# A change to a kernel

A Trainium2 kernel in raw Bass. Each change is traced through the code before it is run; then its result is given, and at the end why.

## The inputs

From the reference program:

~~~python
kernel_name = 'mk_gnn_resnorm_d4_gnn_r8_2a2450'
~~~

The reference program's inputs, by name, type and shape:

~~~text
x: float32 [3750, 128]
src: int32 [123750]
dst: int32 [123750]
edge_attr_10: float32 [123750, 10]
edge_attr_4: float32 [123750, 4]
edge_type_32: int32 [123750]
edge_weight: float32 [123750]
edge_weight1: float32 [123750, 1]
node_vec1: float32 [3750, 1]
L0_gnn_basis1: float32 [8, 128, 128]
L0_gnn_coeff1: float32 [32, 8]
L0_gnn_bias1: float32 [128]
L0_gnn_basis2: float32 [8, 128, 128]
L0_gnn_coeff2: float32 [32, 8]
L0_gnn_bias2: float32 [128]
L1_gnn_weight: float32 [128, 128]
L1_gnn_bias: float32 [128]
L2_gnn_W1: float32 [128, 128]
L2_gnn_as1: float32 [8, 16]
L2_gnn_ad1: float32 [8, 16]
L2_gnn_b1: float32 [128]
L2_gnn_W2: float32 [128, 128]
L2_gnn_as2: float32 [8, 16]
L2_gnn_ad2: float32 [8, 16]
L2_gnn_b2: float32 [128]
L3_gnn_W_sc0: float32 [32, 32]
L3_gnn_W_sc1: float32 [32, 32]
L3_gnn_W_l10: float32 [32, 32]
L3_gnn_W_l11: float32 [32, 32]
L3_gnn_W_l20: float32 [64, 32]
L3_gnn_W_l21: float32 [64, 32]
L3_gnn_W_fc1: float32 [10, 100]
L3_gnn_W_fc2: float32 [100, 128]
~~~

## The kernel

This version passes the check below. Parts that the changes do not touch are left out, as marked.

~~~python
from contextlib import ExitStack, contextmanager
import math
import concourse.bass as bass
from concourse import mybir
F32 = mybir.dt.float32
BF16 = mybir.dt.bfloat16
F16 = mybir.dt.float16
I32 = mybir.dt.int32
ALU = mybir.AluOpType
ACT = mybir.ActivationFunctionType
AX_X = mybir.AxisListType.X
DVE_ENGINE = mybir.EngineType.DVE
P = 128
N, E, D = 3750, 123750, 128
REL, BASES = 32, 8
HEADS, CH = 8, 16
# ... lines 17 to 21 left out
SLOT_BUFS = 16
PHASES = 3
GRPS = -(-(N + E) // (P * SLOT_BUFS * PHASES)) * PHASES
TILES = SLOT_BUFS * GRPS
SLOTS = TILES * P
SB = 8
# ... lines 28 to 34 left out
REC = 20
R_SRC, R_TAB, R_DST, R_W, R_W1, R_START, R_EA, R_LEN = 0, 1, 2, 3, 4, 5, 6, 10
FIRSTS = -(-TILES // P)
UNIT = 3
# ... lines 39 to 42 left out
PIECE = TILES // PIECES
assert PIECE * PIECES == TILES
TABLE_WIDTH = D + 2 * HEADS
USED = -(-(N + E) // P)
WHOLE = USED // (SLOT_BUFS * PHASES) * PHASES
USED_GRPS = -(-USED // SLOT_BUFS)
LAST_TILES = USED - (USED_GRPS - 1) * SLOT_BUFS
assert 4 < LAST_TILES <= 8 and USED_GRPS - WHOLE == PHASES
# ... lines 51 to 56 stand in the diff
    def __init__(self, sem):
        self.sem, self.base = sem, 0
    def at(self, n):
        return self.base + n
    def passed(self, n):
        self.base += n
class Env:
    def __init__(self, nc, ctx):
        self.nc, self.ctx, self.signals, self.scope = nc, ctx, {}, 0
    def sig(self, name):
        if name not in self.signals:
            self.signals[name] = Signal(self.nc.alloc_semaphore(name=f"{name}_{self.scope}"))
        return self.signals[name]
    @contextmanager
    def own_signals(self):
        held = set(self.signals)
# ... lines 73 to 77 left out
    def keep(self, name, shape, dt, ctx=None):
        t = (ctx or self.ctx).enter_context(self.nc.sbuf_tensor(name, shape, dt))
        return t
def stage_memory(nc, ctx, tag):
    def sb(name, shape, dt):
        return ctx.enter_context(nc.sbuf_tensor(f"{tag}_{name}", shape, dt))
    def ps(name, shape, dt):
        return ctx.enter_context(nc.psum_tensor(f"{tag}_{name}", shape, dt))
    return sb, ps
def over_columns(ap, count):
    return ap.unsqueeze(2).to_broadcast([ap.shape[0], ap.shape[1], count])
def over_rows(ap, count):
    return ap.unsqueeze(1).to_broadcast([ap.shape[0], count, ap.shape[1]])
def setup(env, inp, till_sorted):
    nc = env.nc
    env.ident = env.keep("ident", [P, P], F32)
    env.ident_bf = env.keep("ident_bf", [P, P], BF16)
    env.iota_bf = env.keep("iota_bf", [P, P], BF16)
    env.iota_row = env.keep("iota_row", [P, P], F32)
    env.above = env.keep("above", [P, P], F32)
    env.below = env.keep("below", [P, P], F32)
    env.ones = env.keep("ones", [P, P], F32)
    env.tile_mask = env.keep("tile_mask", [P, SLOT_BUFS], F32)
    env.head_mask = env.keep("head_mask", [P, HEADS], F32)
    env.head_sel = env.keep("head_sel", [P, HEADS], F32)
    env.head_sel_t = env.keep("head_sel_t", [HEADS, P], F32)
    env.head_rows = env.keep("head_rows", [P, P], F32)
    env.tile_sel = env.keep("tile_sel", [P, SLOT_BUFS], F32)
    env.other_tile = env.keep("other_tile", [P, SLOT_BUFS], F32)
    env.first_idx = env.keep("first_idx", [P, FIRSTS], I32)
    env.x = env.keep("x", [P, BLKS + 1, D], F32)
    env.stats = env.keep("stats", [P, BLKS, 6], F32)
    env.mean = env.keep("mean", [P, BLKS], F32)
    env.spread = env.keep("spread", [P, BLKS], F32)
    env.rstd = env.keep("rstd", [P, BLKS], F32)
    env.shift = env.keep("shift", [P, BLKS], F32)
    env.eps = env.keep("eps", [P, 1], F32)
# ... lines 115 to 117 left out
    with ExitStack() as ctx:
        sb, ps = stage_memory(nc, ctx, "setup")
# ... lines 120 to 148 left out
        def _(dve):
            dve.memset(dst[96:P, TAIL:], N).then_inc(zeroed.sem, 1)
# ... lines 151 to 163 left out
        def _(pe):
            pe.wait_ge(consts.sem, 3)
            pe.transpose(pt[0:HEADS, 0:P], env.head_sel[:, :], env.ident[:, :]).then_inc(sel_t.sem, 1)
        @block.sync
        def _(sp):
# ... lines 169 to 173 left out
            sp.dma_start(env.x[0:LAST, BLKS - 1, :], inp["x"][(BLKS - 1) * P:N, :]).then_inc(x_in.sem, 16)
# ... lines 175 to 188 left out
        sb, ps = stage_memory(nc, ctx, "sort")
# ... lines 190 to 206 left out
def count_edges(env, inp, dst, records, layers, lo_rows, parts):
# ... lines 208 to 217 left out
    with ExitStack() as ctx:
        sb, ps = stage_memory(nc, ctx, "count")
# ... lines 220 to 231 left out
        ident = sb("ident", [P, P], F16)
# ... lines 233 to 242 left out
        turn_ps = ps("turn", [P, 1024], F16)
        cnt = ps("cnt", [P, 512], F32)
        sums = ps("sums", [P, 512], F32)
# ... lines 246 to 251 left out
        def _(sp):
# ... lines 253 to 263 left out
            for half in range(halves):
                for k, (frm, coeff) in enumerate(layers):
                    part = half * len(layers) + k
                    own = slice(part * BASES, (part + 1) * BASES)
# ... lines 268 to 280 left out
            rows = records.rearrange("(p q) k -> p q k", p=P)
# ... lines 282 to 396 left out
def place_edges(env, records, lo_rows, weights_dram, table, parts):
# ... lines 398 to 407 left out
    with ExitStack() as ctx:
        sb, ps = stage_memory(nc, ctx, "place")
# ... lines 410 to 412 left out
        earlier = sb("earlier", [P, 2, SB, P], F16)
# ... lines 414 to 420 left out
        rows = sb("rows", [P, row_bufs, SB], I32)
# ... lines 422 to 425 left out
        own = [ps(f"own{j}", [P, SB, 64], F32) for j in range(2)]
        out_ps = [ps(f"out{j}", [P, cols], F32) for j in range(2)]
        fixed = ps("fixed", [P, 512], F32)
        digits, above, lane = fixed[:, 0:P], fixed[:, P:2 * P], fixed[:, 2 * P:2 * P + 1]
        turn_ps = ps("turn", [P, 512], F32)
# ... lines 431 to 585 left out
            def keep(n):
                act.wait_ge(s["table_made"], n + 1)
                if n < mixes:
                    group, at = n // 2, n % 2 * cols
                    if group >= 2 and n % 2 == 0:
                        act.wait_ge(mix_stored[group % 2], 16 * HALVES * (group // 2))
                    act.copy(mixed[:, group % 2, at:at + cols], out_ps[n % 2][:, :]).then_inc(s["table_out"], 1)
                    return
                n -= mixes
                half, at = n // 4, n % 4 * cols
                if half == 2 and n % 4 == 0:
                    for h in range(2):
                        act.wait_ge(mix_stored[h], 16 * HALVES * groups // 2)
                if half >= 3 and n % 4 == 0:
                    act.wait_ge(stored[half % 3], 16 * (half // 3))
                act.copy(made[half % 3][:, at:at + cols], out_ps[n % 2][:, :]).then_inc(s["table_out"], 1)
                if n % chunks == 0 and n // chunks + 1 < BLKS:
                    keep_x(n // chunks + 1)
# ... lines 604 to 643 left out
    def keep(name, shape):
        return env.keep(name, shape, F32)
    env.rel_bias = keep("rel_bias", [P, 1])
    env.gcn_w = keep("gcn_w", [P, D])
    env.gcn_bias = keep("gcn_bias", [P, D])
    env.gat_w = [keep(f"gat_w{k}", [P, TABLE_WIDTH]) for k in range(2)]
    env.gat_bias1 = keep("gat_bias1", [P, 1])
    env.gat_bias2 = keep("gat_bias2", [P, D])
    env.attr = keep("attr", [P, BLKS])
    env.wy = keep("wy", [P, D])
    env.w_out = keep("w_out", [P, 4, D])
    env.fc1 = keep("fc1", [8 * LEN, 8, HID])
    env.w2 = keep("w2", [HID, D + 2 * MUL])
class ReloadAndPrepare(Beside):
    WEIGHTS_AT, X_AT, X_STEP = 140, 90, 4
    def __init__(self, env, inp, records, weights_dram, weights, acc):
        self.env, self.inp, self.records, self.weights_dram, self.weights, self.acc = env, inp, records, weights_dram, weights, acc
    def memory(self, sb, ps):
        env = self.env
        self.rec = self.acc[:, 1, 0:3 * PIECE * REC].rearrange("p (j q k) -> p j q k", j=3, k=REC)
# ... lines 664 to 671 left out
        self.turn_ps = ps("turn", [P, 512], F32)
        self.small_ps = self.turn_ps
# ... lines 674 to 677 left out
    def sync(self, sp):
        env, inp, s = self.env, self.inp, self.s
        rows = self.records.rearrange("(p q) k -> p q k", p=P)
        for c in range(PIECES):
# ... lines 682 to 684 left out
            sp.dma_start(self.rec[:, c % 3, :, :], rows[:, c * PIECE:(c + 1) * PIECE, :]).then_inc(self.got[c % 3], 16)
# ... lines 686 to 719 left out
    def act(self, act):
        env, s = self.env, self.s
        def weigh(c):
            own = slice(c * PIECE, (c + 1) * PIECE)
# ... lines 724 to 726 left out
            act.copy(env.start[:, own], self.rec[:, c % 3, :, R_START]).then_inc(s["weighed"], 1)
# ... lines 728 to 736 left out
        act.copy(self.w_t[:, :, :].rearrange("p k d -> p (k d)"), self.small_ps[:, 0:2 * P]).then_inc(s["w_kept"], 1)
# ... lines 738 to 752 left out
    def pe_at(self, pe, t):
        env, s = self.env, self.s
# ... lines 755 to 769 left out
        if t == self.WEIGHTS_AT + 10:
            pe.wait_ge(s["w_kept"], 1)
            pe.wait_ge(s["att_ready"], 1)
            for k in range(2):
                mm = pe.matmul(self.small_ps[:, 256 + 32 * k:256 + 32 * k + 2 * HEADS], self.w_t[:, k, :],
                               self.per_head[:, k, :], start=True, stop=True)
            mm.then_inc(s["scored"], 1)
        if t == self.WEIGHTS_AT + 20:
            for j in range(FIRSTS):
# ... lines 779 to 781 left out
    def take(self, dve, c):
        env, s, rec = self.env, self.s, self.rec[:, c % 3, :, :]
        own = slice(c * PIECE, (c + 1) * PIECE)
# ... lines 785 to 791 stand in the diff
                          ALU.subtract).then_inc(s["placed"], 1)
    def clear(self, dve, acc):
        env, s = self.env, self.s
        for c in range(2):
            self.take(dve, c)
        for t in (self.wy_in[:, :], self.w_in[:, :, :, :], env.fc1[:, :, :]):
            dve.memset(t, 0.0)
        dve.memset(env.attr[:, :], 0.0).then_inc(s["zeroed"], 1)
# ... lines 800 to 806 stand in the diff
    def dve_at(self, dve, t):
        env, s = self.env, self.s
        if t % 5 == 0 and 2 <= t // 5 < PIECES:
# ... lines 810 to 832 left out
def second_table(env, weights, table, hidden, bias, hidden_rows, bases):
# ... lines 834 to 836 left out
    with ExitStack() as ctx:
        sb, ps = stage_memory(nc, ctx, "table2")
# ... lines 839 to 843 left out
        turn_ps = [ps(f"turn{j}", [P, cols], F32) for j in range(2)]
# ... lines 845 to 849 left out
        rows = table.rearrange("(n r) f -> n (r f)", r=REL)
        block = ctx.enter_context(nc.Block(no_gpsimd_drain=True))
        @block.scalar
        def _(act):
            def produce(blk, h):
                act.wait_ge(s["made"], blk * chunks + chunks)
                act.activation(h_t[:, h, :], hidden[:, bass.ds(blk * P, P)], ACT.Relu, bias=bias_sb[:, 0:1]).then_inc(s["ready"], 1)
            act.sem_inc(s["out_act"], 2)
# ... lines 858 to 864 left out
            with act.Fori(0, BLKS // 2) as i:
                for h in range(2):
# ... lines 867 to 869 left out
                    for c in range(0, chunks, 2):
                        act.wait_ge(s["made"], blk * chunks + (2 * chunks + c + 1))
                        act.copy(row[:, h, c * cols:(c + 1) * cols], out_ps[c % 4][:, :]).then_inc(s["out_act"], 1)
        @block.vector
        def _(dve):
            dve.sem_inc(s["out_dve"], 2)
            for q, nodes in enumerate(quads):
                dve.wait_ge(s["turned"], q + 1)
                dve.tensor_copy(row[:, 0, nodes], turn_ps[q % 2][:, 0:nodes.stop - nodes.start]).then_inc(s["turn_kept"], 1)
# ... lines 879 to 886 left out
        def _(pe):
            pe.sem_inc(s["made"], 2 * chunks)
# ... lines 889 to 905 left out
        def _(sp):
            sp.dma_start(bias_sb[:, :], bias.rearrange("(f o) -> f o", o=1)).then_inc(s["bias_in"], 16)
            sp.sem_inc(stored[1], 16)
            for q in range(1, len(quads), 2):
                sp.wait_ge(s["turn_kept"], q + 1)
                own = slice(quads[q - 1].start // P, quads[q].stop // P)
                sp.dma_start(hidden_rows.rearrange("(b p) f -> p b f", p=P)[:, own, :], node_rows[:, own, :]).then_inc(s["rows_out"], 16)
            sp.wait_ge(s["rows_out"], 16 * (len(quads) // 2))
            sp.sem_inc(stored[0], 16)
            with sp.Fori(0, BLKS // 2) as i:
                for h in range(2):
# ... lines 917 to 919 left out
                    sp.dma_start(rows[bass.ds(blk * P, P), :], row[:, h, :]).then_inc(stored[h], 16)
# ... lines 921 to 923 left out
        def _(pool):
            pool.wait_ge(s["rows_out"], 16 * (len(quads) // 2))
            for n, t in enumerate(bases.tiles):
                pool.indirect_dma_start(bases.stash(n), None, hidden_rows,
                                        bass.IndirectOffsetOnAxis(ap=env.src_idx[:, t:t + 1], axis=0)).then_inc(s["early_in"], 16)
            pool.wait_ge(s["early_in"], 16 * len(bases.tiles))
def gather_rows(pool, env, table, idx, bufs, landed, free, free_at, count=TILES):
    depth = bufs.shape[1]
    for t in range(count):
        if t >= depth:
            pool.wait_ge(free, free_at(t - depth + 1))
        pool.indirect_dma_start(bufs[:, t % depth, :], None, table,
                                bass.IndirectOffsetOnAxis(ap=idx[:, t:t + 1], axis=0)
# ... lines 937 to 943 stand in the diff
        act.wait_ge(ready, ready_at)
    for k in range(count):
        last = act.activation(dist[:, k, :], env.iota_row[:, :], ACT.Abs, scale=-1.0, bias=env.dst_rel[:, bass.ds(tile + k, 1)])
    last.then_inc(made, 1)
    act.wait_ge(made, made_at)
    act.activation(hot, dist[:, 0:count, :], ACT.Relu, scale=-1.0, bias=1.0).then_inc(ready, count)
class ByBases(Beside):
# ... lines 951 to 954 left out
        self.env, self.basis_in, self.coeff_in = env, inp["L0_gnn_basis2"], inp["L0_gnn_coeff2"]
# ... lines 956 to 958 left out
        order = sorted([(t - self.TURN, "rows", n) for n, t in enumerate(self.tiles)]
                       + [(28 * q + self.KIND, "kinds", q) for q in range(self.QUADS)]
                       + [(28 * q + self.MIX, "mix", q) for q in range(self.QUADS)])
# ... lines 962 to 981 left out
        self.turn_ps = ps("turn", [P, 512], F32)
# ... lines 983 to 1008 left out
    def pe_at(self, pe, t):
        s = self.s
        n, q = self.turned_at(t, self.TURN), self.quad_at(t, self.KIND)
        if n is not None:
            pe.wait_ge(s["kept"], self.turn_no["rows", n])
            pe.transpose(self.turn_ps[:, 0:P], self.stash(n), self.env.ident[:, :]).then_inc(s["turned"], 1)
        if q is not None:
            pe.wait_ge(s["kinds_made"], q + 1)
            pe.wait_ge(s["kept"], self.turn_no["kinds", q])
            pe.transpose(self.turn_ps[:, P:2 * P], self.kinds[:, :], self.env.ident[:, :]).then_inc(s["turned"], 1)
        q = self.quad_at(t, self.MIX)
        if q is not None:
            if q == 0:
                pe.wait_ge(s["loaded"], 16 * 5)
            pe.wait_ge(s["kept"], self.turn_no["mix", q])
# ... lines 1024 to 1026 left out
        if n is not None:
            pe.wait_ge(s["kept"], self.turn_no["rows", n] + 1)
# ... lines 1029 to 1034 left out
    def dve_at(self, dve, t):
# ... lines 1036 to 1040 left out
        if n is not None:
            dve.wait_ge(s["kept"], self.turn_no["mix", n // 4] + 1)
# ... lines 1043 to 1050 left out
    def act(self, act):
        s, multiplied = self.s, self.env.sig("sum_multiplied")
        for t in range(USED):
            n, q = self.turned_at(t, self.TURN), self.quad_at(t, self.KIND)
            if n is not None:
                act.wait_ge(s["turned"], self.turn_no["rows", n] + 1)
                act.copy(self.rows_t[:, :], self.turn_ps[:, 0:P]).then_inc(s["kept"], 1)
            if q is not None:
                act.wait_ge(s["turned"], self.turn_no["kinds", q] + 1)
                act.copy(self.kinds_t[:, :], self.turn_ps[:, P:2 * P]).then_inc(s["kept"], 1)
            q = self.quad_at(t, self.MIX)
            if q is not None:
                act.wait_ge(s["turned"], self.turn_no["mix", q] + 1)
                act.copy(self.share[:, q % 2, :], self.turn_ps[:, 2 * P:2 * P + 4 * BASES]).then_inc(s["kept"], 1)
            n = self.turned_at(t, self.MULTIPLY)
            if n is not None:
                act.wait_ge(s["kept"], self.turn_no["mix", n // 4] + 1)
                act.wait_ge(s["made"], n + 1)
                if n:
                    act.wait_ge(multiplied.sem, multiplied.at(self.tiles[n - 1] + 1))
# ... lines 1071 to 1078 left out
def sum_over_slots(env, tag, idx, table, weight, acc, degree=False, beside=None, banks=BANKS, stream=0, bases=None):
# ... lines 1080 to 1083 left out
    with ExitStack() as ctx:
        sb, ps = stage_memory(nc, ctx, tag)
        rows = sb("rows", [P, depth, D], F32)
        hot = sb("hot", [P, HOTS, P], F32)
        sums = [ps(f"sums{j}", [P, 512], F32) for j in range(banks)]
# ... lines 1089 to 1148 left out
        def _(pe):
            beside.pe_first(pe)
            for t in range(USED):
                beside.pe_at(pe, t)
                bank = sums[t % banks]
# ... lines 1154 to 1200 left out
def finish_layer(env, tag, how, table, weights=None, width=None, scale=None):
    nc = env.nc
    with ExitStack() as ctx:
        sb, ps = stage_memory(nc, ctx, tag)
        made = [ps(f"made{j}", [P, 512], F32) for j in range(4)]
        turn = [ps(f"turn{j}", [P, 512], F32) for j in range(2)]
        out = [ps(f"out{j}", [P, 512], F32) for j in range(2)]
        x_t = sb("x_t", [P, 2, UNIT * P], F32)
        rows = sb("rows", [P, BLKS, width], F32) if weights is not None else None
# ... lines 1210 to 1311 left out
        def _(act):
# ... lines 1313 to 1318 left out
            def keep(u):
                act.wait_ge(s["turned"], u + 1)
                if u >= 2:
                    act.wait_ge(s["applied"], u - 1)
                act.copy(x_t[:, u % 2, :], turn[u % 2][:, 0:UNIT * P]).then_inc(s["kept"], 1)
            def root(g):
                act.wait_ge(s["measured"], g + 1)
                own = pair_blocks(g)
# ... lines 1327 to 1349 left out
        def _(sp):
            count = 0
            for g in range(PAIRS):
                last = g == PAIRS - 1
                for part in ((2 * g,), (2 * g + 1,)) if last else ((2 * g, 2 * g + 1),):
                    own, u = slice(part[0] * UNIT, (part[-1] + 1) * UNIT), part[-1]
# ... lines 1356 to 1365 left out
                    sp.dma_start(table.rearrange("(b p) f -> p b f", p=P)[:, own, :], frm[:, own, :]).then_inc(s["stored"], 16)
# ... lines 1367 to 1371 left out
        self.env, self.acc = env, acc
    def produce(self, pe, to, blk):
        return pe.transpose(to, self.acc[:, 0, blk * P:(blk + 1) * P], self.env.ident[:, :])
def relational_layer(env, inp, records, weights_dram, table, x_table, hidden_rows, acc, flags):
    bases = ByBases(env, inp, acc, flags)
    with ExitStack() as ctx:
        weights = ctx.enter_context(env.nc.sbuf_tensor("rel_weights", [P, REL, D], F32))
# ... lines 1379 to 1384 left out
class GraphSum(Beside):
    CROSSING_AT = 560
    def __init__(self, env, flags, acc):
        self.env, self.flags, self.acc = env, flags, acc
    def memory(self, sb, ps):
# ... lines 1390 to 1392 left out
        self.turn_ps = ps("x_turn", [P, 512], F32)
        self.flag_ps = self.turn_ps
        self.s = {n: self.env.sig(f"graph_{n}").sem for n in ("x_turned", "x_kept", "wide", "turned", "kept", "by_tile", "folded", "crossed")}
# ... lines 1396 to 1404 left out
    def act(self, act):
        for q in self.quads():
            cols = slice(q * 512, min(NPAD, q * 512 + 512))
            act.wait_ge(self.s["x_turned"], q + 1)
            act.copy(self.acc[:, 0, cols], self.turn_ps[:, 0:cols.stop - cols.start]).then_inc(self.s["x_kept"], 1)
        for g in range(GRPS):
            act.wait_ge(self.s["kept"], g + 1)
            act.copy(self.wide[:, :, :], over_columns(self.env.start[:, g * SLOT_BUFS:(g + 1) * SLOT_BUFS], HEADS)).then_inc(self.s["wide"], 1)
    def clear(self, dve, acc):
# ... lines 1414 to 1424 left out
        dve.drain().then_inc(s["kept"], 1)
# ... lines 1426 to 1429 left out
    def pe_at(self, pe, t):
        s = self.s
        g = t // 8
        if t % 8 == 4 and g < GRPS:
# ... lines 1434 to 1436 left out
            pe.transpose(self.flag_ps[:, 0:P], self.wide[:, :, :].rearrange("p c h -> p (c h)"), self.env.ident[:, :]).then_inc(s["turned"], 1)
# ... lines 1438 to 1444 left out
    def dve_at(self, dve, t):
        flags, s = self.flags, self.s
        g = t // 8
        if t % 8 == 5 and g < GRPS:
# ... lines 1449 to 1453 left out
            dve.tensor_scalar(flags["entered"][:, g:g + 1], self.flag_ps[:, 0:1], -BIG, None, ALU.mult).then_inc(s["kept"], 1)
            dve.drain()
            dve.tensor_tensor_scan(flags["lead"][:, cols], flags["reset"][:, cols], flags["reset"][:, cols], 0.0, ALU.min, ALU.min)
        if t == self.CROSSING_AT - 8:
# ... lines 1458 to 1461 left out
            dve.tensor_tensor(self.by_tile[:, 0:TILES].rearrange("p (g k) -> p g k", k=SLOT_BUFS),
                              over_columns(self.row_crossed[:, :], SLOT_BUFS), over_rows(self.env.tile_mask[:, :], GRPS),
                              ALU.mult).then_inc(s["by_tile"], 1)
        if t in (self.CROSSING_AT + 4, self.CROSSING_AT + 12):
# ... lines 1466 to 1468 left out
            dve.tensor_copy(flags["crossed"][:, cols], self.turn_ps[0:HEADS, 0:cols.stop - cols.start]).then_inc(s["crossed"], 1)
class GraphEnd(Finish):
    def __init__(self, env, acc):
        self.env, self.acc = env, acc
# ... lines 1473 to 1500 left out
def attend(env, tag, table, flags, first_dst, acc, added_to_x=None):
    nc = env.nc
    width = D + 2 * HEADS
    with ExitStack() as ctx:
        sb, ps = stage_memory(nc, ctx, tag)
        rows = sb("rows", [P, PHASES * SLOT_BUFS, width], F32)
        scores = sb("scores", [P, PHASES, 2, SLOT_BUFS, HEADS], F32)
# ... lines 1508 to 1513 left out
        numer = sb("numer", [P, PHASES, P], F32)
        ends = sb("ends", [P, SLOT_BUFS], F32)
        chain = sb("chain", [HEADS, SLOT_BUFS + 1], F32)
        picked = sb("picked", [P, SLOT_BUFS], F32)
        came_in = sb("came_in", [P, 1], F32)
        first_max = sb("first_max", [P, 1], F32)
        drop = sb("drop", [P, SLOT_BUFS], F32)
        factor_row = sb("factor_row", [P, SLOT_BUFS], F32)
# ... lines 1522 to 1535 stand in the diff
        sig = {n: env.sig(f"attend_{n}") for n in names}
        s = {n: x.sem for n, x in sig.items()}
        v = {n: x.at for n, x in sig.items()}
        held = PHASES * SLOT_BUFS
        first_rows = p_wide[:, 0, :, :].rearrange("p k d -> p (k d)")[:, 0:FIRSTS * width].rearrange("p (j f) -> p j f", j=FIRSTS)
        first_wide = p_wide[:, 1, 0:FIRSTS, :].rearrange("p j (k h) -> p j k h", h=HEADS)
        firsts_ps = small_ps[:, 256:256 + HEADS * FIRSTS]
        firsts = {n: env.sig(f"first_{n}") for n in ("gathered", "spread", "turned")}
        block = ctx.enter_context(nc.Block(no_gpsimd_drain=True))
        def tiles_of(g):
            return LAST_TILES if isinstance(g, int) and g == USED_GRPS - 1 else SLOT_BUFS
        def turns_of(g):
            return range(-(-tiles_of(g) // 4))
        @block.gpsimd
        def _(pool):
            for j in range(FIRSTS):
                pool.indirect_dma_start(first_rows[:, j, :], None, table,
                                        bass.IndirectOffsetOnAxis(ap=env.first_idx[:, j:j + 1], axis=0)
                                        ).then_inc(firsts["gathered"].sem, 16)
            gather_rows(pool, env, table, env.src_idx, rows, landed, s["multiplied"],
                        lambda n: v["multiplied"](held + n), count=USED)
        @block.sync
        def _(sp):
            with sp.Fori(0, WHOLE // PHASES) as i:
                for k in range(held):
                    sp.wait_ge(landed[k].sem, i * 16 + landed[k].at(16))
                    sp.sem_inc(s["arrived"], 1)
            for k in range(USED - WHOLE * SLOT_BUFS):
                sp.wait_ge(landed[k].sem, landed[k].at(16 * (WHOLE // PHASES + 1)))
                sp.sem_inc(s["arrived"], 1)
        @block.scalar
        def _(act):
            def take_scores(g, f, turn):
# ... lines 1569 to 1572 left out
                act.wait_ge(s["arrived"], g * SLOT_BUFS + v["arrived"](min(4 * turn + 4, tiles_of(g))))
                act.copy(scores[:, f, 0, four, :], rows[:, bufs, D:D + HEADS])
                act.copy(scores[:, f, 1, four, :], rows[:, bufs, D + HEADS:width]).then_inc(s["scores_staged"], 1)
            def stage_resets(g):
                act.copy(next_reset[:, :], flags["reset"][:, bass.ds(g * P + 1, P)])
            def exponentials(g, f):
                act.wait_ge(s["shifted"], g + v["shifted"](1))
                act.activation(numer[:, f, :], score[:, :], ACT.Exp)
                act.activation(factor_row[:, :], drop[:, :], ACT.Exp).then_inc(s["exped"], 1)
                if not isinstance(g, int) or g + 1 < USED_GRPS:
                    stage_resets(g + 1)
            def keep_numerators(g, f):
                act.wait_ge(s["p_turned"], g + v["p_turned"](1))
                act.copy(p_col[:, :], p_ps[f][:, 0:P])
                act.copy(factor[:, f, :], factor_ps).then_inc(s["p_ready"], 1)
                act.wait_ge(s["p_ready"], g + v["p_ready"](1))
                for turn in turns_of(g):
                    act.copy(p_wide[:, f, 4 * turn:4 * turn + 4, :].rearrange("p k (h c) -> p (k h) c", c=CH),
                             over_columns(p_col[:, 4 * turn * HEADS:4 * (turn + 1) * HEADS], CH)).then_inc(s["wide_ready"], 1)
            def build(g, turn):
                act.wait_ge(s["multiplied"], g * SLOT_BUFS + v["multiplied"](held - SLOT_BUFS + 4 * turn + 4))
                to = slice(turn % 4 * 4, turn % 4 * 4 + 4)
                one_hots_on_act(act, env, g * SLOT_BUFS + 4 * turn, 4, dist, hot[:, to, :], s["dist_ready"],
                                g * 4 + v["dist_ready"](turn + 1), s["hot_ready"],
                                None if turn == 0 else g * SLOT_BUFS + v["hot_ready"](4 * turn))
            for turn in range(2):
                build(0, turn)
            stage_resets(0)
            for g in range(2):
                for turn in range(4):
                    take_scores(g, g, turn)
# ... lines 1604 to 1619 left out
            for f in range(PHASES - 1):
                g = WHOLE + f
                build(g, 2)
                if f == 0:
                    for turn in turns_of(g + 2):
                        take_scores(g + 2, 2, turn)
                build(g, 3)
                build(g, 4)
                exponentials(g + 1, f + 1)
                keep_numerators(g + 1, f + 1)
                build(g, 5)
        @block.vector
        def _(dve):
            def softmax_step(g, step):
                cols = bass.ds(g * P, P)
                source, dest = turn_ps[:, 0, 0:P], turn_ps[:, 1, 0:P]
                if step == 1:
                    dve.wait_ge(s["turned"], g + v["turned"](PHASES + 1))
                    dve.scalar_tensor_tensor(own_dst[:, 1:P], flags["goes_on"][:, bass.ds(g * P + 1, P - 1)], 1.0,
                                             dest[:, 1:P], ALU.subtract, ALU.mult)
                    dve.tensor_copy(own_dst[:, 0:1], first_dst[:, bass.ds(g, 1)])
                    dve.drain()
                    dve.tensor_tensor_scan(neg_dst[:, :], flags["goes_on"][:, cols], own_dst[:, :], 0.0, ALU.mult, ALU.add)
                elif step == 2:
                    dve.drain()
                    dve.tensor_tensor(score[:, :], source, neg_dst[:, :], ALU.subtract).then_inc(s["kept"], 1)
                elif step == 3:
                    dve.drain()
                    dve.scalar_tensor_tensor(score[:, :], score[:, :], 0.2, score[:, :], ALU.mult, ALU.max)
# ... lines 1649 to 1651 left out
                elif step == 5:
                    dve.drain()
                    dve.tensor_scalar(ends[:, :], env.tile_mask[:, :], so_far[:, P - 1:P], None, ALU.mult).then_inc(s["ends_ready"], 1)
                    dve.tensor_tensor_scan(largest[:, ::-1], next_reset[:, ::-1], so_far[:, ::-1], -BIG, ALU.add,
                                           ALU.max)
                elif step == 7:
# ... lines 1658 to 1660 left out
                    dve.tensor_tensor_scan(chain[:, 1:], flags["crossed"][:, bass.ds(g * SLOT_BUFS, SLOT_BUFS)],
                                           fold_ps[0:HEADS, :], chain[:, 0:1], ALU.add, ALU.max).then_inc(s["chained"], 1)
# ... lines 1663 to 1675 left out
                    dve.tensor_tensor(score[:, :], score[:, :], largest[:, :], ALU.subtract).then_inc(s["shifted"], 1)
            dve.memset(acc[:, :, :], 0.0)
            dve.memset(factor[:, PHASES - 1, :], 0.0)
            if added_to_x is not None:
# ... lines 1680 to 1689 stand in the diff
                                         over_columns(env.tile_sel[:, :], HEADS), ALU.mult)
            last.then_inc(firsts["spread"].sem, 1)
            dve.wait_ge(firsts["turned"].sem, firsts["turned"].at(1))
            dve.tensor_scalar(first_dst[:, :], firsts_ps, -1.0, None, ALU.mult)
            dve.drain()
# ... lines 1695 to 1721 stand in the diff
                    group(i * PHASES + f, f)
            for f in range(PHASES):
                group(WHOLE + f, f, last=f == PHASES - 1)
        @block.tensor
        def _(pe):
            def turn_scores(g, f):
                pe.wait_ge(s["scores_staged"], g * 4 + v["scores_staged"](len(turns_of(g))))
                pe.wait_ge(s["kept"], g + v["kept"](1))
                for k in range(2):
                    mm = pe.transpose(turn_ps[:, k, 0:P], scores[:, f, k, :, :].rearrange("p k h -> p (k h)"), env.ident[:, :])
                mm.then_inc(s["turned"], 1)
            def fold_ends(g):
                pe.wait_ge(s["ends_ready"], g + v["ends_ready"](1))
                pe.matmul(fold_ps[0:HEADS, :], env.head_sel[:, :], ends[:, :], start=True, stop=True).then_inc(s["folded"], 1)
            def spread_chain(g):
                pe.wait_ge(s["chained"], g + v["chained"](1))
                pe.matmul(spread_ps, env.ident[:, :], flags["entered"][:, bass.ds(g, 1)].to_broadcast([P, SLOT_BUFS]),
                          start=True, stop=False)
                pe.matmul(spread_ps, env.head_sel_t[:, :], chain[:, 0:SLOT_BUFS], start=False, stop=True).then_inc(s["spread"], 1)
            def turn_numerators(g, f):
                pe.wait_ge(s["exped"], g + v["exped"](1))
                pe.transpose(p_ps[f][:, 0:P], numer[:, f, :], env.ident[:, :])
                pe.matmul(factor_ps, env.head_rows[:, :], factor_row[:, :], start=True, stop=True).then_inc(s["p_turned"], 1)
            pe.sem_inc(s["multiplied"], held)
            pe.sem_inc(s["turned"], PHASES)
            pe.wait_ge(firsts["spread"].sem, firsts["spread"].at(1))
            for j in range(FIRSTS):
                mm = pe.matmul(firsts_ps[:, j * HEADS:(j + 1) * HEADS], first_wide[:, j, :, :].rearrange("p k h -> p (k h)"),
# ... lines 1750 to 1753 left out
            spread_chain(0)
            turn_numerators(0, 0)
            def group(g, f, last=False):
# ... lines 1757 to 1763 stand in the diff
                        turn_scores(g + 1, next_f)
                    elif k == 6:
                        fold_ends(g + 1)
# ... lines 1767 to 1769 left out
                        turn_numerators(g + 1, next_f)
                    if k % 4 == 0:
                        pe.wait_ge(s["wide_ready"], g * 4 + v["wide_ready"](k // 4 + 1))
# ... lines 1773 to 1781 stand in the diff
                    group(i * PHASES + f, f)
            for f in range(PHASES):
                group(WHOLE + f, f, last=f == PHASES - 1)
        turns = 4 * (USED_GRPS - 1) + len(turns_of(USED_GRPS - 1))
        for n, count in (("arrived", USED), ("scores_staged", turns), ("turned", USED_GRPS + PHASES), ("kept", USED_GRPS + 1),
# ... lines 1787 to 1793 stand in the diff
        for n, count in (("gathered", 16 * FIRSTS), ("spread", 1), ("turned", 1)):
            firsts[n].passed(count)
def pick_denominators(pe, env, acc, to):
    for b in range(BLKS):
        mm = pe.matmul(to[:, b * HEADS:(b + 1) * HEADS], acc[:, 1, b * P:(b + 1) * P], env.ident[:, 0:P:CH], start=True, stop=True)
# ... lines 1799 to 1803 left out
def between_attentions(env, acc, table):
# ... lines 1805 to 1807 left out
    with ExitStack() as ctx:
        sb, ps = stage_memory(nc, ctx, "between")
# ... lines 1810 to 1813 left out
        rows = sb("rows", [P, BLKS, width], F32)
        den_ps = ps("den", [P, 512], F32)
        spread_ps = [ps(f"spread{j}", [P, 512], F32) for j in range(3)]
# ... lines 1817 to 1847 left out
        def _(dve):
# ... lines 1849 to 1853 left out
            for u in range(UNITS):
# ... lines 1855 to 1857 left out
                dve.tensor_tensor(mean[:, u % 2, :], acc[:, 0, u * cols:(u + 1) * cols], spread_ps[u % 3][:, 0:cols],
                                  ALU.mult).then_inc(s["divided"], 1)
# ... lines 1860 to 1864 left out
        def _(act):
            def widen(u):
                if u >= 3:
                    act.wait_ge(s["spread"], u - 2)
                own = inverse[:, u * UNIT * HEADS:(u + 1) * UNIT * HEADS]
                act.copy(wide[:, u % 3, :, :], over_columns(own, CH)).then_inc(s["widened"], 1)
# ... lines 1871 to 1881 left out
        def _(sp):
            for g in range(PAIRS):
                own = slice(2 * g * UNIT, 2 * (g + 1) * UNIT)
                sp.wait_ge(s["taken"], 2 * g + 2)
                sp.dma_start(table.rearrange("(b p) f -> p b f", p=P)[:, own, :], rows[:, own, :]).then_inc(s["stored"], 16)
# ... lines 1887 to 1889 left out
        self.env, self.acc = env, acc
# ... lines 1891 to 1910 left out
def run_flags(env, ctx):
    def sb(name, shape, dt=F32):
        return ctx.enter_context(env.nc.sbuf_tensor(f"flags_{name}", shape, dt))
# ... lines 1914 to 1917 left out
def gat_layer(env, flags, acc, table):
    with ExitStack() as ctx:
        first_dst = ctx.enter_context(env.nc.sbuf_tensor("gat_first_dst", [P, HEADS * FIRSTS], F32))
# ... lines 1921 to 1923 left out
def convolve(env, tag, table, records, fc1, w2, acc):
# ... lines 1925 to 1928 left out
    with ExitStack() as ctx:
        sb, ps = stage_memory(nc, ctx, tag)
        rec = sb("rec", [P, TILES + SLOT_BUFS, REC], F32)
        rows = sb("rows", [P, SLOT_BUFS, D], F32)
        hot = sb("hot", [P, 8, P], F32)
# ... lines 1934 to 1942 left out
        sums = [ps(f"sums{j}", [P, 512], F32) for j in range(4)]
# ... lines 1944 to 2028 left out
                dve.wait_ge(s["multiplied"], tile + (SLOT_BUFS - 1))
                dve.wait_ge(s["added"], tile + 2)
# ... lines 2031 to 2055 left out
        def _(pe):
# ... lines 2057 to 2071 left out
            pe.sem_inc(s["multiplied"], SLOT_BUFS)
# ... lines 2073 to 2077 left out
            def group(g, count):
                for k in range(count):
# ... lines 2080 to 2097 left out
                    pe.wait_ge(s["added"], tile + 1)
# ... lines 2099 to 2102 left out
                    mm.then_inc(s["multiplied"], 1)
# ... lines 2104 to 2108 left out
def finish_tensor_layer(env, acc, out):
    nc = env.nc
    with ExitStack() as ctx:
        sb, ps = stage_memory(nc, ctx, "tpout")
        made = [ps(f"made{j}", [P, 512], F32) for j in range(4)]
        turn = [ps(f"turn{j}", [P, 512], F32) for j in range(2)]
        x_t = sb("x_t", [P, 4, UNIT * P], F32)
        s = {n: env.sig(f"tpout_{n}").sem for n in ("turned", "kept", "made", "freed", "measured", "rooted", "shifted", "normed", "normed_last", "stored")}
# ... lines 2117 to 2120 left out
        def _(pe):
            def turn_x(u):
                if u >= 2:
                    pe.wait_ge(s["kept"], u - 1)
# ... lines 2125 to 2127 left out
            def make(u):
                pe.wait_ge(s["kept"], u + 1)
# ... lines 2130 to 2165 left out
        def _(act):
            def keep(u):
                act.wait_ge(s["turned"], u + 1)
                if u >= 4:
                    act.wait_ge(s["made"], u - 3)
                act.copy(x_t[:, u % 4, :], turn[u % 2][:, 0:UNIT * P]).then_inc(s["kept"], 1)
# ... lines 2172 to 2177 left out
            def root(g):
                act.wait_ge(s["measured"], g + 1)
                own = pair_blocks(g)
                act.activation(env.rstd[:, own], env.rstd[:, own], ACT.Sqrt, bias=env.eps[:, 0:1]).then_inc(s["rooted"], 1)
# ... lines 2182 to 2191 left out
        def _(sp):
# ... lines 2193 to 2199 left out
            sp.dma_start(out[(BLKS - 1) * P:N, :], env.x[0:LAST, BLKS - 1, :]).then_inc(s["stored"], 16)
# ... lines 2201 to 2206 left out
def build(nc, inp, out):
    with ExitStack() as ctx:
# ... lines 2209 to 2211 left out
        env = Env(nc, ctx)
# ... lines 2213 to 2223 left out
        relation_layers = [(inp["L0_gnn_basis1"], inp["L0_gnn_coeff1"]), (inp["L0_gnn_basis2"], inp["L0_gnn_coeff2"])]
        with env.own_signals():
            sort_edges(env, inp, dst, records, relation_layers, weights_dram, relation_rows)
# ... lines 2227 to 2233 stand in the diff
        env.tab_idx = env.keep("tab_idx", [P, TILES + SLOT_BUFS], I32, till_summed)
        env.w = env.keep("w", [P, TILES + SLOT_BUFS], F32, till_summed)
        env.w1 = env.keep("w1", [P, TILES + SLOT_BUFS], F32, till_summed)
        env.start = env.keep("start", [P, TILES + SLOT_BUFS], F32, till_summed)
# ... lines 2238 to 2265 left out
~~~

## The check

Each version is built for the chip and then run in the instruction-level simulator with its race detector on. The run must end, and the outputs must be finite and agree with the reference within bounds. A version can fail by a data race, a semaphore race, a deadlock, NaN or inf, wrong values, a read of memory that it has not written, or a refusal by the build. The simulator fills memory that was never written with NaN and refuses most reads of bytes that still belong to an earlier tile. The race detector takes semaphore waits and drains, with what follows from them, as order. Queue order serves between TensorE's matmuls and transposes, except in the row-tile case below; on another engine it does not order a compute instruction's write after an earlier compute instruction's read, whatever the distance. It also counts as data races, when nothing orders them, two engines on one PSUM bank and 32-partition quadrant, reads included; two matmuls from different row tiles of one tiling mode into one bank and quadrant; and two Pool instructions in which different Q7 cores both read or both write the same 16 partitions, the cores being counted from each operand's start partition. A wait on an engine's compute instruction covers its earlier compute instructions. Most reads of SBUF or PSUM bytes last written under another tensor's name are refused, padding included.

## Change 1, to the kernel above

~~~diff
--- before.py
+++ after.py
@@ -51,6 +51,8 @@
 BANKS = 6
 HOTS = 6
 HALVES = 2
+LEAD = 4
+LANES = 6
 BIG = 1e30
 EPS = 1e-5
 class Signal:
@@ -785,7 +787,7 @@
         dve.wait_ge(self.got[c % 3], 16 * (c // 3 + 1))
         dve.tensor_copy(env.tab_idx[:, own], rec[:, :, R_TAB]).then_inc(s["indexed"], 1)
         dve.tensor_copy(self.dst[:, own], rec[:, :, R_DST]).then_inc(s["dst_ready"], 1)
-        dve.tensor_copy(env.win[:, 2 + own.start:2 + own.stop], rec[0:1, :, R_DST])
+        dve.tensor_copy(env.win[:, LEAD + own.start:LEAD + own.stop], rec[0:1, :, R_DST])
         dve.tensor_copy(env.src_idx[:, own], rec[:, :, R_SRC])
         dve.wait_ge(s["based"], c + 1)
         dve.tensor_tensor(env.dst_rel[:, own], self.dst[:, own], self.base_ps[:, c % 2, 0:PIECE],
@@ -800,7 +802,7 @@
         dve.memset(acc[:, :, :], 0.0)
         dve.memset(self.acc[:, 0, NPAD:], 0.0)
         dve.memset(self.dst[:, TILES:], 0.0)
-        dve.memset(env.win[:, 0:2], N)
+        dve.memset(env.win[:, 0:LEAD], N)
         for t, fill in ((env.src_idx, 0), (env.tab_idx, 0), (env.dst_rel, 200.0), (env.w, 0.0), (env.w1, 0.0), (env.start, 0.0)):
             dve.memset(t[:, TILES:], fill)
         dve.wait_ge(s["weighed"], 2)
@@ -937,7 +939,7 @@
                                 ).then_inc(landed[t % len(landed)].sem, 16)
 def window_starts(env, g, late=0):
     return env.nc.values_load_multi_w_load_instructions(
-        env.win[0:1, bass.ds(g * SLOT_BUFS + (2 - late), SLOT_BUFS)], engines=[DVE_ENGINE], min_val=0, max_val=N,
+        env.win[0:1, bass.ds(g * SLOT_BUFS + (LEAD - late), SLOT_BUFS)], engines=[DVE_ENGINE], min_val=0, max_val=N,
         skip_runtime_bounds_check_because="sorted destinations are node numbers")[1]
 def one_hots_on_act(act, env, tile, count, dist, hot, made, made_at, ready, ready_at):
     if ready_at is not None:
@@ -1522,14 +1524,15 @@
         p_col = sb("p_col", [P, P], F32)
         p_wide = sb("p_wide", [P, PHASES, SLOT_BUFS, D], F32)
         factor = sb("factor", [P, PHASES, SLOT_BUFS], F32)
-        scaled = sb("scaled", [P, 4, HEADS, CH], F32)
+        scaled = sb("scaled", [P, LANES, HEADS, CH], F32)
         hot = sb("hot", [P, SLOT_BUFS, P], F32)
         dist = sb("dist", [P, 4, P], F32)
         turn_ps = ps("turn", [P, 2, 256], F32)
         p_ps = [ps(f"p{f}", [P, 512], F32) for f in range(PHASES)]
         small_ps = ps("small", [P, 512], F32)
         fold_ps, spread_ps, factor_ps = (small_ps[:, k * SLOT_BUFS:(k + 1) * SLOT_BUFS] for k in range(3))
-        sums = [ps(f"sums{j}", [P, 2, 256], F32) for j in range(3)]
+        sums_ps = [ps(f"sums{j}", [P, 2, 2, P], F32) for j in range(LANES // 2)]
+        sums = [sums_ps[n // 2][:, n % 2, :, :] for n in range(LANES)]
         landed = [env.sig(f"landed{k}") for k in range(PHASES * SLOT_BUFS)]
         names = ("arrived", "scores_staged", "turned", "kept", "ends_ready", "folded", "chained", "spread", "shifted",
                  "exped", "p_turned", "p_ready", "wide_ready", "dist_ready", "hot_ready", "scaled_ready", "multiplied", "added")
@@ -1680,10 +1683,10 @@
                 x = env.x[:, 0:BLKS, :]
                 dve.tensor_tensor(x, x, over_rows(added_to_x, BLKS), ALU.add)
             dve.memset(chain[:, :], -BIG)
-            for j in range(3):
-                dve.memset(sums[j][:, :, :], 0.0)
+            for bank in sums_ps:
+                dve.memset(bank[:, :, :, :], 0.0)
             dve.sem_inc(s["kept"], 1)
-            dve.drain().then_inc(s["added"], 1)
+            dve.drain().then_inc(s["added"], LANES - LEAD)
             dve.wait_ge(firsts["gathered"].sem, firsts["gathered"].at(16 * FIRSTS))
             for j in range(FIRSTS):
                 last = dve.tensor_tensor(first_wide[:, j, :, :], over_rows(first_rows[:, j, D + HEADS:width], SLOT_BUFS),
@@ -1695,27 +1698,27 @@
             for step in range(12):
                 softmax_step(0, step)
             def add(tile, buf, start):
-                dve.wait_ge(s["multiplied"], tile + v["multiplied"](held - 1))
-                dve.wait_ge(s["added"], tile + v["added"](1))
-                before, bank = (buf - 2) % held, sums[(buf - 2) % 3]
+                dve.wait_ge(s["multiplied"], tile + v["multiplied"](held - LEAD + 1))
+                dve.wait_ge(s["added"], tile + v["added"](LANES - LEAD))
+                before, bank = (buf - LEAD) % held, sums[(buf - LEAD) % LANES]
                 first = acc[:, :, bass.ds(start, 1)]
                 dve.scalar_tensor_tensor(first, first, factor[:, before // SLOT_BUFS, before % SLOT_BUFS:before % SLOT_BUFS + 1],
                                          bank[:, :, 0:1], ALU.mult, ALU.add)
                 others = acc[:, :, bass.ds(start + 1, P - 1)]
                 dve.tensor_tensor(others, others, bank[:, :, 1:P], ALU.add).then_inc(s["added"], 1)
             def group(g, f, last=False):
-                starts = window_starts(env, g, late=2)
+                starts = window_starts(env, g, late=LEAD)
                 dve.wait_ge(s["p_ready"], g + v["p_ready"](1))
                 for k in range(tiles_of(g)):
-                    tile, j, buf = g * SLOT_BUFS + k, k % 4, f * SLOT_BUFS + k
-                    dve.tensor_tensor(scaled[:, j, :, :], rows[:, buf, 0:D].rearrange("p (h c) -> p h c", h=HEADS),
+                    tile, buf = g * SLOT_BUFS + k, f * SLOT_BUFS + k
+                    dve.tensor_tensor(scaled[:, buf % LANES, :, :], rows[:, buf, 0:D].rearrange("p (h c) -> p h c", h=HEADS),
                                       over_columns(p_ps[f][:, k * HEADS:(k + 1) * HEADS], CH),
                                       ALU.mult).then_inc(s["scaled_ready"], 1)
                     if not last:
                         softmax_step(g + 1, k)
                     add(tile, buf, starts[k])
                 if last:
-                    for k in range(tiles_of(g), tiles_of(g) + 2):
+                    for k in range(tiles_of(g), tiles_of(g) + LEAD):
                         add(g * SLOT_BUFS + k, f * SLOT_BUFS + k, starts[k])
             with dve.Fori(0, WHOLE // PHASES) as i:
                 for f in range(PHASES):
@@ -1757,7 +1760,8 @@
                 next_f = (f + 1) % PHASES
                 pe.wait_ge(s["p_ready"], g + v["p_ready"](1))
                 for k in range(tiles_of(g)):
-                    tile, j, bank = g * SLOT_BUFS + k, k % 4, sums[(f * SLOT_BUFS + k) % 3]
+                    tile, lane = g * SLOT_BUFS + k, (f * SLOT_BUFS + k) % LANES
+                    bank = sums[lane]
                     if last:
                         pass
                     elif k == 0:
@@ -1773,9 +1777,9 @@
                     pe.wait_ge(s["scaled_ready"], tile + v["scaled_ready"](1))
                     pe.wait_ge(s["hot_ready"], tile + v["hot_ready"](1))
                     pe.wait_ge(s["added"], tile + v["added"](1))
-                    pe.matmul(bank[:, 0, 0:P], scaled[:, j, :, :].rearrange("p h c -> p (h c)"), hot[:, k, :], start=True,
+                    pe.matmul(bank[:, 0, :], scaled[:, lane, :, :].rearrange("p h c -> p (h c)"), hot[:, k, :], start=True,
                               stop=True)
-                    pe.matmul(bank[:, 1, 0:P], p_wide[:, f, k, :], hot[:, k, :], start=True,
+                    pe.matmul(bank[:, 1, :], p_wide[:, f, k, :], hot[:, k, :], start=True,
                               stop=True).then_inc(s["multiplied"], 1)
             with pe.Fori(0, WHOLE // PHASES) as i:
                 for f in range(PHASES):
@@ -1787,7 +1791,7 @@
                          ("ends_ready", USED_GRPS), ("folded", USED_GRPS), ("chained", USED_GRPS), ("spread", USED_GRPS),
                          ("shifted", USED_GRPS), ("exped", USED_GRPS), ("p_turned", USED_GRPS), ("p_ready", USED_GRPS),
                          ("wide_ready", turns), ("dist_ready", 4 * USED_GRPS - 2), ("hot_ready", 16 * USED_GRPS - 8),
-                         ("scaled_ready", USED), ("multiplied", USED + held), ("added", USED + 3)):
+                         ("scaled_ready", USED), ("multiplied", USED + held), ("added", USED + LANES)):
             sig[n].passed(count)
         for k in range(held):
             landed[k].passed(16 * len(range(k, USED, held)))
@@ -2227,7 +2231,7 @@
         till_sorted.close()
         env.src_idx = env.keep("src_idx", [P, TILES + PHASES * SLOT_BUFS], I32)
         env.dst_rel = env.keep("dst_rel", [P, TILES + SLOT_BUFS], F32)
-        env.win = env.keep("win", [1, 2 + TILES], I32)
+        env.win = env.keep("win", [1, LEAD + TILES], I32)
         small_tensors(env)
         acc = env.keep("acc", [P, 2, ACC], F32, till_attended)
         flags = run_flags(env, till_flagged)
~~~

### Trace

1. The hunks, in order.
- `LEAD = 4`, `LANES = 6` are added.
- `take`: the copy into `env.win` moves from offset 2 to offset 4.
- `clear`: `env.win[:, 0:LEAD]` is filled with N.
- `window_starts`: the offset becomes `LEAD - late`.
- `attend` memory: `scaled` grows from 4 to 6 lanes. The three PSUM tensors `[P, 2, 256]` become `sums_ps[j]` of `[P, 2, 2, P]`, and `sums[n] = sums_ps[n // 2][:, n % 2]` gives six lanes.
- DVE start: three memsets over `sums_ps`; `added` is primed with 2 instead of 1.
- `add`: waits become `multiplied >= tile + held - 3` and `added >= tile + 2`; it handles tile `buf - 4` from lane `(buf - 4) % 6`. `scaled` is indexed by `buf % 6`; the tail runs 4 adds.
- PE `group`: `lane = (f*16 + k) % 6` picks both `scaled` and `sums`.
- `passed` for `added` becomes `USED + 6`.
- `env.win` widens to `LEAD + TILES`.

2. Constants. N + E = 127500. USED = ceil(127500/128) = 997. GRPS = ceil(127500/6144) * 3 = 63, TILES = 1008. WHOLE = 997 // 48 * 3 = 60, USED_GRPS = 63, LAST_TILES = 997 - 992 = 5, which meets both asserts. held = 48, and 48 % 6 = 0, so `buf % LANES` equals `tile % 6` across the `Fori` trips.

3. `env.win`. Writes: `[0:4]` by memset, `[4 + own.start : 4 + own.stop]` over pieces covering 1008 tiles, so 4..1011 of width 1012. In `attend`, `late = 4` reads `g*16 .. g*16+15`; entry `g*16 + k` holds the destination of tile `g*16 + k - 4`, the tile that `add` handles. For g = 0 the first four entries are N. In the last group `starts[k]` runs to k = 5 + 4 - 1 = 8, below 16. Callers with `late = 0` or `late = 2` read at offset 4 or 2, which shifts with the data by the same 2; the highest read for g = 62, late = 0 is 992 + 4 + 15 = 1011, in bounds. Nothing unwritten is read here.

4. PSUM space and geometry. Each `sums_ps[j]` is 2*2*128*4 = 2048 bytes per partition, one bank, the same as the old 2*256*4. The total stays at 1 + 3 + 1 + 3 = 8 banks. Lane n lies in bank n // 2, bytes 0..1023 for even n and 1024..2047 for odd n. Lanes 0 and 1 share a bank, as do 2 and 3, and 4 and 5. Each matmul writes 128 fp32 columns with `start=True, stop=True`, so nothing accumulates; the Trainium skill, page "PSUM — Partial Sum Buffer", states that the first-matmul flag clears the written-bits and not the data, so the neighbour lane's values survive. `scaled` grows by 2*128*4 = 1 KiB per partition; the SBUF total cannot be formed from the printed lines.

5. `multiplied`, relative to its base. `pe.sem_inc(s["multiplied"], held)` gives 48, and it reads 48 + t + 1 after tile t. `add(tile)` waits for `tile + 45`, met when t = tile - 4 is done: 48 + tile - 3. That is the tile it reads, so the read follows the write. For tile = 0..3 the wait of 45..48 is met by the priming, the lanes are (-4..-1) % 6 = 2..5, zeroed by the memsets, and `before` is 44..47, in `factor[:, 2, 12:16]`, zeroed by `dve.memset(factor[:, PHASES - 1, :], 0.0)`. The last add, tile 1000, waits for 1045 = 48 + 997, which is reached.

6. `added`. It starts at 2 and reads 2 + a + 1 after `add(a)`. `add(tile)` waits for `tile + 2`, met by `add(tile - 1)`. The total is 2 + 997 + 4 = 1003 = USED + 6, matching `passed`. The PE waits `pe.wait_ge(s["added"], tile + v["added"](1))`, met when a + 3 >= tile + 1, so after `add(tile - 2)`, which emptied the lane of tile - 6. That is the previous user of the same lane, so the same bytes are not overwritten early.

7. `scaled` reuse. The write of `scaled[:, buf % 6]` for tile t follows `add(t - 1)` on the DVE, whose wait covered matmuls up to t - 5. The last reader of that lane is matmul t - 6, so the overwrite is ordered. Rows and `p_ps` reads are unchanged.

8. Does the shared bank bring two engines together? The PE writes tile t into bank (t % 6) // 2 once `add(t - 2)` is done. Not ordered before that matmul are `add(t - 1)`, reading tile t - 5, and later ones. Not ordered after it are the adds up to `add(t + 3)`, since `add(t + 4)` is the first to wait for matmul t. So the adds t - 1 .. t + 3, reading tiles t - 5 .. t - 1, have no order with matmul t, apart from other semaphores. `scaled_ready >= tile + 1` comes from the DVE multiply for tile t, which stands after `add(t - 1)` in the DVE queue, and a wait on an engine's compute instruction covers its earlier compute instructions. So `add(t - 1)` is ordered before matmul t, and tile t - 5, the bank partner when t is even, is safe. That leaves `add(t) .. add(t + 3)`, reading tiles t - 4 .. t - 1.

9. Those four reads, by bank. For even t the partner lane is (t + 1) % 6, that of tiles t - 5 and t + 1, not in the range. For odd t the partner lane is (t - 1) % 6, that of tile t - 1, read by `add(t + 3)`. Its waits are `multiplied >= t + 48`, matmul t - 1 done, and `added`, a DVE count. Neither says matmul t is done. With t = 1: `add(4)` reads `sums[0]` in bank 0 after matmul 0 only, while matmul 1 writes `sums[1]` in bank 0 on all 128 partitions.

10. Does another wait on the DVE close it? Before `add(t + 3)` come `softmax_step(g + 1, k)` waits. Step 1 waits on `turned`, raised by `turn_scores` at k = 0, before matmul 0 of the group. Steps 2, 3 and 5 hold only drains; any waits of steps 4, 7 and later are in lines left out. The last group has no softmax steps: g = 62, tile 993 has buf 33, lane 3, bank 1; `add(996)` reads buf 36 - 4 = 32, lane 2, bank 1, after waiting for 996 + 45 = 1041, which is matmul 992. The `p_ready` wait at the group's head precedes matmul 993. So `bank[:, :, 0:1]` of lane 2 is read with no order against the write of lane 3. The Trainium skill, page "PSUM — Partial Sum Buffer", states that two engines on one bank and quadrant collide even at disjoint columns, and the check counts that as a data race. In the old code each tile owned a whole bank, and the unordered adds t and t + 1 read banks (t - 2) % 3 and (t - 1) % 3, never t % 3.

11. Weighing. Indices, counts and lane reuse agree, so no deadlock, unwritten read or wrong value follows from the printed lines. The one fault is the pairing of lanes in a bank: for odd tiles such as 993 the DVE read in `add(t + 3)` and matmul t share a bank with no wait between them. It recurs through the loop and is shown fully by printed lines in the last group. The PE often runs ahead in time, but no semaphore gives that order. The forecast is a data race on a `sums_ps` bank in the first `attend`.

Verdict before the run: it fails with a data race (chance of passing: 9 in 100).

### Result

The version failed with a data race.

~~~text
PsumBankConflict: PSUM bank conflict (core 0): DVE READ(gat1sum_sums0) and the earlier PE WRITE(gat1sum_sums0) both use PSUM bank 5, partitions 0-31, and nothing orders them: the earlier instruction is PE instruction #11622 and engine DVE is only synchronized with PE instructions through #11620.
Prior Instruction I-83077 :  PE Matmult out=[dt.float32@gat1sum_sums0_set+384:[[512, 128], [1, 128]]] in=[dt.float32@gat1sum_hot_set+128:[[2048, 128], [1, 128]], dt.float32@gat1sum_p_wide_set+128:[[6144, 128], [1, 128]]] start_tensor_calc=True stop_tensor_calc=True tile_size=(128, 128) tile_position=(0, 0)  update:S[attend_multiplied_4]++1
Current Instruction I-81206 : DVE TensorScalarPtr out=[dt.float32@acc_set:R[DVE_tmp_81204][[7936, 128], [3968, 2]]] in=[dt.float32@acc_set:R[DVE_tmp_81204][[7936, 128], [3968, 2]], dt.float32@gat1sum_factor_set:[[48, 128], [1, 1]], dt.float32@gat1sum_sums0_set:[[512, 128], [128, 2]]] op0=AluOpType.mult reverse0=False op1=AluOpType.add reverse1=False apply_transpose=False is_tensor_scalar_addr=False is_scalar_tensor_tensor=True is_tensor_tensor_scan=False negate_second_output=False 
~~~

## Trying a fix

Step 9 found this: `gat1sum_sums0` at +384 is lane 1, buf 1; the DVE reads lane 0, buf 0. PE #11622 is unordered, DVE sees #11620. Even-buf adds are to wait for the partner matmul too, capped at the last tile; separate banks, with the other PSUM tensors as they are, would exceed eight.

~~~diff
--- before.py
+++ after.py
@@ -1699,5 +1699,8 @@
                 softmax_step(0, step)
             def add(tile, buf, start):
-                dve.wait_ge(s["multiplied"], tile + v["multiplied"](held - LEAD + 1))
+                done = 2 - buf % 2
+                if isinstance(tile, int):
+                    done = min(done, USED + LEAD - tile)
+                dve.wait_ge(s["multiplied"], tile + v["multiplied"](held - LEAD + done))
                 dve.wait_ge(s["added"], tile + v["added"](LANES - LEAD))
                 before, bank = (buf - LEAD) % held, sums[(buf - LEAD) % LANES]
~~~

An even `add(a)` now waits for matmul a - 3, the odd partner, before reading tile a - 4. The next pair's matmuls stay behind both adds through `scaled_ready`. The wait is looser than the old one for a - 2, so no new cycle is expected. Without the cap, `add(1000)` would want 1046 of 1045 and deadlock. A fault hidden later, in left-out lines, remains the main risk. Chance of passing: 88 in 100.

The patched version passed the check.

The pass confirms that the wait for the odd partner matmul closes the bank conflict and brings no deadlock; no chip ran it. This cures the fault: six lanes, half-bank packing and four-tile lead stay, but each even add, save the capped `add(1000)`, now trails matmul a - 3, giving up one tile of overlap there. The `min` cap was not tested alone.

## Why change 1 failed

The Trainium skill, page "PSUM — Partial Sum Buffer", sets the rule: two engines on one bank and quadrant need order between them, whichever columns they touch. Before the change each of the three `sums` had a whole bank. By that page an overlap on a chip raises `PSUM_COLLISION` and mostly gives the reader wrong data; no chip run was made.

The trace in hindsight. The forecast was right. Steps 8 to 10 decided it and hold, and step 9 named the reported pair. Step 10 left any waits of softmax step 4 and later to left-out lines; the message settles that none of those before `add(4)` covers tile 1's matmuls. Step 3 spoke of callers with `late = 0` or `late = 2` that are not printed, and step 4 could not form the SBUF total, which the completed build settles. The trace named no second fault, and the patched version showed none.

To carry over. When a change packs two pipeline lanes into one PSUM bank, list for each access the accesses by another engine, reads or writes, that nothing orders against it, and compare them by bank and quadrant rather than by lane or bytes.
